# A change to a kernel

A Trainium2 kernel in Tile for eight cores. Each change is traced through the code before it is run; then its result is given, and at the end why.

## The inputs

From the reference program:

~~~python
kernel_name = 'mk_decoder_postln_d1_seqx_r8_51a411'
~~~

The reference program's inputs, by name, type and shape, before any split over the cores:

~~~text
x: bfloat16 [4, 256, 256]
ctx_512: bfloat16 [4, 256, 64]
L0_attn_Wq: bfloat16 [256, 256]
L0_attn_Wk: bfloat16 [256, 64]
L0_attn_Wv: bfloat16 [256, 64]
L0_attn_Wo: bfloat16 [256, 256]
L0_xattn_W0: bfloat16 [8, 64, 32]
L0_xattn_a_self0: bfloat16 [8, 32]
L0_xattn_a_neigh0: bfloat16 [8, 32]
L0_xattn_b0: bfloat16 [8, 32]
L0_xattn_W1: bfloat16 [8, 256, 32]
L0_xattn_a_self1: bfloat16 [8, 32]
L0_xattn_a_neigh1: bfloat16 [8, 32]
L0_xattn_b1: bfloat16 [8, 32]
L0_ffn_gate_w: bfloat16 [256, 8]
L0_ffn_gate_b: bfloat16 [8]
L0_ffn_w1: bfloat16 [8, 256, 1024]
L0_ffn_b1: bfloat16 [8, 1024]
L0_ffn_w2: bfloat16 [8, 1024, 256]
L0_ffn_b2: bfloat16 [8, 256]
~~~

## The kernel

This version passes the check below.

~~~python
import numpy as np
import concourse.bass as bass
from concourse import mybir
from concourse.kernels.custom_comms.operand import DstId, remote_transfer
from concourse.libnrt import PhysicalAddress, get_dma_mask_from_physical, logical_to_physical_core_id
BF = mybir.dt.bfloat16
F32 = mybir.dt.float32
F32R = mybir.dt.float32r
U32 = mybir.dt.uint32
I32 = mybir.dt.int32
ACT = mybir.ActivationFunctionType
ALU = mybir.AluOpType
AX = mybir.AxisListType
ENG = mybir.EngineType
G8 = [list(range(8))]
ISQ = float(1.0 / np.sqrt(np.float32(8.0)))
def input_shard_spec():
    return {
        "x": (("core_a", "core_b"), None, None),
        "ctx_512": (("core_a", "core_b"), None, None),
    }
def _tables():
    theta = (1.0 / 10000.0 ** (2.0 * np.arange(4, dtype=np.float32) / 8)).astype(np.float32)
    ang = np.arange(256, dtype=np.float32)[:, None] * theta[None, :]
    cos, sin = np.cos(ang).astype(np.float32), np.sin(ang).astype(np.float32)
    pair = (np.arange(128) % 8) // 2
    sign = np.where(np.arange(128) % 2 == 0, -1.0, 1.0).astype(np.float32)
    ck, sk = cos.T[pair], sin.T[pair] * sign[:, None]
    rope = np.concatenate([ck, sk], 1)
    row = np.arange(128)
    maskj = (((row % 32) // 8)[:, None] == np.arange(4)[None, :]).astype(np.float32)
    iota = np.broadcast_to(np.arange(8, dtype=np.float32)[None], (128, 8))
    heads = ((row // 8)[:, None] == (row // 8)[None, :]).astype(np.float32)
    grp = ((row[:, None] // 4) == np.arange(8)[None, :]).astype(np.float32)
    rep = ((row[:, None] % 4) == np.arange(4)[None, :]).astype(np.float32)
    misc = np.concatenate([maskj, iota, heads, grp, rep], 1)
    causal, bias = [], []
    for r in range(2):
        causal.append((row[:, None] <= (2 * np.arange(64) + r)[None, :]).astype(np.float32))
        bias.append(np.where(np.arange(256)[None, :] <= (2 * row + r)[:, None], 0.0, -1.0e30).astype(np.float32))
    sel = np.zeros((8, 8, 128), np.float32)
    for h in range(8):
        sel[h, h] = 1.0
    c = np.ascontiguousarray
    return c(rope), c(misc), c(np.stack(causal)), c(np.stack(bias)), sel.reshape(8, 1024)
def _route(arm, rank, sender=None):
    def phys_of(r):
        return logical_to_physical_core_id(arm.logical - arm.logical % 8 + r, arm.node_id_4, trn_type="TRN2")
    phys = phys_of(rank)
    mask = get_dma_mask_from_physical(arm.pa.phys if sender is None else phys_of(sender), phys)
    pa = PhysicalAddress.from_phys(phys)
    return DstId(rid=pa.rid, pnc=pa.pnc), [e for e in range(16) if mask >> e & 1]
def _mask(engines):
    return sum(1 << e for e in engines)
def kernel(tc, ins, outs):
    nc = tc.nc
    out = outs[0]
    rope_np, misc_np, causal_np, bias_np, sel_np = _tables()
    rope_t = nc.inline_tensor(rope_np, name="tab_rope")
    misc_t = nc.inline_tensor(misc_np, name="tab_misc")
    causal_t = nc.inline_tensor(causal_np, name="tab_causal")
    bias_t = nc.inline_tensor(bias_np, name="tab_bias")
    sel_t = nc.inline_tensor(sel_np, name="tab_sel")
    with (
        tc.tile_pool(name="sb", bufs=1) as sb,
        tc.tile_pool(name="wk", bufs=3) as wk,
        tc.tile_pool(name="ps_sc", bufs=4, space=bass.MemoryType.PSUM) as ps_sc,
        tc.tile_pool(name="ps_mm", bufs=2, space=bass.MemoryType.PSUM) as ps_mm,
        tc.tile_pool(name="ps_pv", bufs=2, space=bass.MemoryType.PSUM) as ps_pv,
        tc.manual_schedule(),
    ):
        def sct(name):
            return ps_sc.tile([128, 512], F32, name=name, tag="sc")
        def mmt(name):
            return ps_mm.tile([128, 512], F32, name=name, tag="mm")
        def pvt(name):
            return ps_pv.tile([128, 512], F32, name=name, tag="pv")
        wz = sb.tile([128, 512], BF, name="wz")
        nc.vector.memset(wz[:], 0.0)
        identf = sb.tile([128, 128], F32, name="identf")
        nc.gpsimd.memset(identf[:], 0.0)
        nc.gpsimd.affine_select(out=identf[:], in_=identf[:], compare_op=ALU.not_equal, fill=1.0, base=0, pattern=[[-1, 128]], channel_multiplier=1)
        ident = sb.tile([128, 128], BF, name="ident")
        nc.gpsimd.tensor_copy(ident[:], identf[:])
        warm = pvt("warm")
        for _ in range(7):
            nc.tensor.matmul(warm[:], lhsT=wz[:, 0:128], rhs=wz[:], start=True, stop=True)
        x_sb = sb.tile([128, 2, 256], BF, name="x_sb")
        nc.sync.dma_start(out=x_sb[:], in_=ins["x"][0].rearrange("(t p) d -> p t d", p=128))
        wkk = sb.tile([128, 2, 64], BF, name="wkk")
        nc.scalar.dma_start(out=wkk[:], in_=ins["L0_attn_Wk"].rearrange("(k p) n -> p k n", p=128))
        wq = sb.tile([128, 2, 256], BF, name="wq")
        nc.scalar.dma_start(out=wq[:], in_=ins["L0_attn_Wq"].rearrange("(k p) n -> p k n", p=128))
        rope = sb.tile([128, 2, 256], F32, name="rope")
        nc.sync.dma_start(out=rope[:], in_=rope_t[:, :].rearrange("p (s n) -> p s n", s=2))
        misc = sb.tile([128, misc_np.shape[1]], F32, name="misc")
        nc.scalar.dma_start(out=misc[:], in_=misc_t[:, :])
        maskj = misc[:, 0:4]
        iota8 = misc[:, 4:12]
        heads = misc[:, 12:140]
        grp8 = misc[0:32, 140:148]
        rep4 = misc[0:32, 148:152]
        wv = sb.tile([128, 2, 64], BF, name="wv")
        nc.scalar.dma_start(out=wv[:], in_=ins["L0_attn_Wv"].rearrange("(k p) n -> p k n", p=128))
        pe_par = nc.tensor.snap(nc.tensor.partition_id() % 2)
        dve_par = nc.vector.snap(nc.vector.partition_id() % 2)
        dve_opar = nc.vector.snap(1 - dve_par)
        sp_par = nc.sync.snap(nc.sync.partition_id() % 2)
        sp_opar = nc.sync.snap(1 - sp_par)
        cmask = sb.tile([128, 64], F32, name="cmask")
        nc.sync.dma_start(out=cmask[:], in_=causal_t[bass.ds(sp_par, 1), :, :].rearrange("a p f -> (a p) f"))
        ctx = sb.tile([128, 2, 64], BF, name="ctx")
        ctx_src = ins["ctx_512"][0].rearrange("(i two) d -> i two d", two=2)
        nc.sync.dma_start(out=ctx[:, 0, :], in_=ctx_src[:, bass.ds(sp_par, 1), :])
        nc.sync.dma_start(out=ctx[:, 1, :], in_=ctx_src[:, bass.ds(sp_opar, 1), :])
        w0 = sb.tile([64, 8, 32], BF, name="w0")
        nc.sync.dma_start(out=w0[:], in_=ins["L0_xattn_W0"].rearrange("h f o -> f h o"))
        def bload(key, rows, n):
            t = sb.tile([rows, n], BF, name="bc_" + key)
            ap = ins[key][:]
            if len(ins[key].shape) == 2:
                ap = ap.rearrange("h o -> (h o)")
            nc.sync.dma_start(out=t[:], in_=ap.rearrange("(a n) -> a n", a=1).broadcast_to([rows, n]))
            return t
        as0 = bload("L0_xattn_a_self0", 64, 256)
        an0 = bload("L0_xattn_a_neigh0", 64, 256)
        b0r = bload("L0_xattn_b0", 1, 256)
        xq = sb.tile([128, 256], BF, name="xq")
        nc.sync.dma_start(out=xq[:], in_=ins["x"][0].rearrange("(i two) d -> i two d", two=2)[:, bass.ds(sp_par, 1), :])
        selr = sb.tile([8, 8, 128], F32R, name="selr")
        nc.sync.dma_start(out=selr[:].bitcast(F32), in_=sel_t[:, :].rearrange("k (h n) -> k h n", h=8))
        wo = sb.tile([64, 4, 256], BF, name="wo")
        wo_src = ins["L0_attn_Wo"].rearrange("(g j d) n -> j g d n", g=8, j=4)
        for j in range(4):
            nc.sync.dma_start(out=wo[:, j, :], in_=wo_src[j])
        w1g = sb.tile([128, 2, 8, 32], BF, name="w1g")
        for k in range(2):
            nc.sync.dma_start(out=w1g[:, k], in_=ins["L0_xattn_W1"][:, 128 * k:128 * k + 128, :].rearrange("h f o -> f h o"))
        as1 = bload("L0_xattn_a_self1", 128, 256)
        an1 = bload("L0_xattn_a_neigh1", 128, 256)
        b1r = bload("L0_xattn_b1", 1, 256)
        gb = bload("L0_ffn_gate_b", 128, 8)
        gw = sb.tile([128, 2, 8], BF, name="gw")
        nc.sync.dma_start(out=gw[:], in_=ins["L0_ffn_gate_w"].rearrange("(k p) e -> p k e", p=128))
        fb1 = sb.tile([64, 128], BF, name="fb1")
        nc.sync.dma_start(out=fb1[:], in_=ins["L0_ffn_b1"].rearrange("e (b p) -> (e b) p", p=128))
        fb2 = sb.tile([8, 256], BF, name="fb2")
        nc.sync.dma_start(out=fb2[:], in_=ins["L0_ffn_b2"][:, :])
        cbias = sb.tile([128, 256], F32, name="cbias")
        nc.sync.dma_start(out=cbias[:], in_=bias_t[bass.ds(sp_par, 1), :, :].rearrange("a p f -> (a p) f"))
        fw1 = sb.tile([128, 8, 2, 1024], BF, name="fw1")
        fw2 = sb.tile([128, 8, 8, 256], BF, name="fw2")
        for e in range(8):
            nc.sync.dma_start(out=fw1[:, e], in_=ins["L0_ffn_w1"][e].rearrange("(k p) f -> p k f", p=128))
            nc.sync.dma_start(out=fw2[:, e], in_=ins["L0_ffn_w2"][e].rearrange("(b p) d -> p b d", p=128))
        nc.scalar.preload_act_table_set("natural_log_exp_and_others")
        vpad = sb.tile([128, 2, 8 * 144], F32R, name="vpad", tag="vpad")
        nc.gpsimd.memset(vpad[:].bitcast(F32), 0.0)
        vdiag = vpad[:].rearrange("p b (g c) -> p b g c", c=144)
        nc.gpsimd.memset(vdiag[:, :, :, 64:72].bitcast(F32), 1.0)
        eps_t = sb.tile([128, 1], F32, name="eps_t")
        nc.gpsimd.memset(eps_t[:], 1e-5)
        ones_r = sb.tile([1, 128], BF, name="ones_r")
        nc.gpsimd.memset(ones_r[:], 1.0)
        ones_c = sb.tile([128, 1], F32, name="ones_c")
        nc.gpsimd.memset(ones_c[:], 1.0)
        identp = sb.tile([128, 128], F32R, name="identp")
        nc.gpsimd.tensor_scalar(identp[:], identf[:], 0.8, None, op0=ALU.mult)
        identn = sb.tile([128, 128], F32R, name="identn")
        nc.gpsimd.tensor_scalar(identn[:], identf[:], -0.8, None, op0=ALU.mult)
        wkr = sb.tile([128, 2, 2, 256], BF, name="wkr")
        wk_src = wkk[:].rearrange("p k (g d) -> p (k g) d", g=8)[:, :, None, :].broadcast_to([128, 16, 4, 8])
        wk_src2 = wkk[:].rearrange("p k (g n two) -> p (k g) n two", g=8, two=2)
        nc.vector.tensor_copy(wkr[:, 0].rearrange("p k (g r d) -> p (k g) r d", g=8, r=4), wk_src)
        wk_dst = wkr[:, 1].rearrange("p k (g r n two) -> p (k g) r n two", g=8, r=4, two=2)
        for i in range(2):
            nc.vector.tensor_copy(wk_dst[:, :, :, :, i], wk_src2[:, :, None, :, 1 - i].broadcast_to([128, 16, 4, 4]))
        wqs = sb.tile([128, 2, 256], BF, name="wqs")
        wq_p = wq[:].rearrange("p k (n two) -> p (k n) two", two=2)
        wqs_p = wqs[:].rearrange("p k (n two) -> p (k n) two", two=2)
        for i in range(2):
            nc.scalar.copy(wqs_p[:, :, i], wq_p[:, :, 1 - i])
        xT = sb.tile([128, 2, 256], BF, name="xT")
        for k in range(2):
            tp = ps_mm.tile([128, 256], BF, name="tp", tag="mm")
            for t in range(2):
                nc.tensor.transpose(tp[:, 128 * t:128 * t + 128], x_sb[:, t, 128 * k:128 * k + 128], ident[:])
            nc.vector.tensor_copy(xT[:, k, :], tp[:])
        xTo = xT[:].rearrange("p k (i two) -> p k two i", two=2)
        rope_own = rope[:].rearrange("p s (i two) -> p s two i", two=2)
        kT = sb.tile([128, 2, 256], F32R, name="kT")
        qr = sb.tile([128, 2, 128], F32, name="qr")
        qbd = sb.tile([128, 2, 4, 128], F32R, name="qbd", tag="qbd")
        kps, qps = [], []
        def proj(b):
            kp = mmt("kp") if b == 0 else pvt("kp")
            qp = mmt("qp") if b == 0 else pvt("qp")
            kps.append(kp)
            qps.append(qp)
            for i in range(2):
                for k in range(2):
                    nc.tensor.matmul(kp[:, 256 * i:256 * i + 256], lhsT=wkr[:, i, k, 128 * b:128 * b + 128], rhs=xT[:, k, :], start=(k == 0), stop=(k == 1))
            for i, w in ((0, wq), (1, wqs)):
                for k in range(2):
                    nc.tensor.matmul(qp[:, 128 * i:128 * i + 128], lhsT=w[:, k, 128 * b:128 * b + 128], rhs=xTo[:, k, bass.ds(pe_par, 1), :], start=(k == 0), stop=(k == 1))
        def rotate(b):
            kt = wk.tile([128, 2, 256], F32, name="kt", bufs=2)
            nc.vector.tensor_tensor(kt[:].rearrange("p s n -> p (s n)"), kps[b][:], rope[:].rearrange("p s n -> p (s n)"), op=ALU.mult)
            nc.gpsimd.tensor_tensor(kT[:, b, :], kt[:, 0, :], kt[:, 1, :], op=ALU.add)
            qt = wk.tile([128, 2, 128], F32, name="qt", bufs=2)
            nc.vector.tensor_tensor(qt[:].rearrange("p s (a n) -> p s a n", a=1), qps[b][:, 0:256].rearrange("p (s a n) -> p s a n", s=2, a=1), rope_own[:, :, bass.ds(dve_par, 1), :], op=ALU.mult)
            nc.vector.tensor_tensor(qr[:, b], qt[:, 0, :], qt[:, 1, :], op=ALU.add)
            for j in range(4):
                if j < 2 or (b == 1 and j < 3):
                    nc.vector.tensor_scalar(qbd[:, b, j, :], qr[:, b], maskj[:, j:j + 1], None, op0=ALU.mult)
                elif b == 0:
                    nc.scalar.activation(qbd[:, b, j, :], qr[:, b], ACT.Copy, scale=maskj[:, j:j + 1])
                else:
                    nc.gpsimd.tensor_scalar(qbd[:, b, j, :], qr[:, b], maskj[:, j:j + 1], None, op0=ALU.mult)
        proj(0)
        proj(1)
        vp = qps[1]
        for t in range(2):
            for k in range(2):
                nc.tensor.matmul(vp[:, 256 + 64 * t:320 + 64 * t], lhsT=xT[:, k, 128 * t:128 * t + 128], rhs=wv[:, k, :], start=(k == 0), stop=(k == 1))
        rotate(0)
        cm4 = cmask[:, None, :].broadcast_to([128, 4, 64])
        def qk(b, t):
            res = []
            for gi in range(4):
                sc = sct("sc")
                rows = slice(32 * gi, 32 * gi + 32)
                if t == 0:
                    nc.tensor.matmul(sc[:], lhsT=kT[rows, b, 0:128], rhs=qbd[rows, b].rearrange("p j q -> p (j q)"), start=True, stop=True, tile_position=(32 * gi, 0))
                else:
                    nc.tensor.matmul(sc[:, 0:256].rearrange("p (j q) -> p j q", j=4), lhsT=kT[rows, b, 128:256], rhs=qbd[rows, b, :, 64:128], start=True, stop=True, tile_position=(32 * gi, 0))
                res.append(sc)
            return res
        def expo(t, scs):
            w = 128 if t == 0 else 64
            pts = []
            for gi in range(4):
                pt = wk.tile([128, 4, w], F32R, name=f"pt{t}", tag=f"pt{t}", bufs=6)
                nc.scalar.activation(pt[:], scs[gi][:, 0:4 * w].rearrange("p (j q) -> p j q", j=4), ACT.Exp, scale=ISQ)
                pts.append(pt)
            return pts
        def mask(t, pts):
            for gi in range(4):
                eng = nc.gpsimd if (t == 1 and gi % 2) else nc.vector
                eng.tensor_tensor(pts[gi][:, :, 0:64], pts[gi][:, :, 0:64].bitcast(F32), cm4, op=ALU.mult)
        def pv_acc(b, t, pts):
            for gi, pt in enumerate(pts):
                g = 4 * b + gi
                lhs = vpad[:, t, 136 * g:136 * g + 128]
                if t == 0:
                    nc.tensor.matmul(pvs[0][:, 0:256].rearrange("p (j q) -> p j q", j=4), lhsT=lhs, rhs=pt[:, :, 0:64], start=(g == 0), stop=(g == 7))
                    nc.tensor.matmul(pvs[1][:, 0:256].rearrange("p (j q) -> p j q", j=4), lhsT=lhs, rhs=pt[:, :, 64:128], start=(g == 0), stop=False)
                else:
                    nc.tensor.matmul(pvs[1][:, 0:256].rearrange("p (j q) -> p j q", j=4), lhsT=lhs, rhs=pt[:], start=False, stop=(g == 7))
        oT = sb.tile([64, 4, 128], F32R, name="oT")
        def normalise(half):
            src = pvs[half]
            lns = wk.tile([64, 256], F32, name="lns", tag="pt1", bufs=6)
            nc.scalar.activation(lns[:], src[64:128, 0:256], ACT.Ln)
            rs = wk.tile([64, 256], F32, name="rs", tag="pt1", bufs=6)
            nc.scalar.activation(rs[:], lns[:], ACT.Exp, scale=-1.0)
            nc.vector.tensor_tensor(oT[:, :, 64 * half:64 * half + 64], src[0:64, 0:256].rearrange("p (j q) -> p j q", j=4), rs[:].rearrange("p (j q) -> p j q", j=4), op=ALU.mult)
        s00 = qk(0, 0)
        p00 = expo(0, s00)
        rotate(1)
        for t in range(2):
            nc.vector.tensor_copy(vdiag[:, t, :, 0:8], vp[:, 256 + 64 * t:320 + 64 * t].rearrange("p (g d) -> p g d", g=8))
        pvs = [pvt("pva"), pvt("pvb")]
        tmp0 = sb.tile([64, 2, 8, 32], F32, name="tmp0")
        for i, a in enumerate((as0, an0)):
            nc.gpsimd.tensor_tensor(tmp0[:, i], w0[:], a[:].rearrange("p (h o) -> p h o", h=8), op=ALU.mult)
        wor = sb.tile([64, 4, 256], F32R, name="wor")
        nc.gpsimd.tensor_copy(wor[:], wo[:])
        s10 = qk(1, 0)
        mask(0, p00)
        p10 = expo(0, s10)
        ctp = ps_mm.tile([64, 2, 128], BF, name="ctp", tag="mm")
        for r in range(2):
            nc.tensor.transpose(ctp[:, r, :], ctx[:, r, :], ident[:])
        pv_acc(0, 0, p00)
        s01 = qk(0, 1)
        mask(0, p10)
        p01 = expo(1, s01)
        pv_acc(1, 0, p10)
        s11 = qk(1, 1)
        mask(1, p01)
        p11 = expo(1, s11)
        cT = sb.tile([64, 2, 128], BF, name="cT")
        nc.vector.tensor_copy(cT[:], ctp[:])
        cTr = sb.tile([64, 2, 128], F32R, name="cTr")
        nc.vector.tensor_copy(cTr[:], ctp[:])
        pv_acc(0, 1, p01)
        mask(1, p11)
        normalise(0)
        wsn0 = sb.tile([64, 16], F32R, name="wsn0")
        with nc.allow_low_precision("fp32r operand"):
            nc.vector.tensor_reduce(wsn0[:], tmp0[:].rearrange("p s h o -> p (s h) o"), axis=AX.X, op=ALU.add)
        kmx = sb.tile([128, 2], F32, name="kmx")
        qmx = sb.tile([128, 2], F32, name="qmx")
        nc.vector.tensor_reduce(qmx[:], qr[:], axis=AX.X, op=ALU.max, apply_absolute_value=True)
        nc.vector.tensor_reduce(kmx[:], kT[:].bitcast(F32), axis=AX.X, op=ALU.max, apply_absolute_value=True)
        nc.vector.tensor_tensor(qmx[:], qmx[:], kmx[:], op=ALU.mult)
        pv_acc(1, 1, p11)
        bdp = mmt("bdp")
        nc.tensor.matmul(bdp[:, 0:2], lhsT=heads, rhs=qmx[:], start=True, stop=True)
        okf = sb.tile([128, 2], F32, name="okf")
        nc.vector.tensor_scalar(okf[:], bdp[:, 0:2], float(np.float32(60.0 / ISQ)), None, op0=ALU.is_le)
        okp = mmt("okp")
        nc.tensor.matmul(okp[0:1, 0:2], lhsT=ones_c[:], rhs=okf[:], start=True, stop=True)
        oki = sb.tile([1, 1], I32, name="oki")
        nc.vector.tensor_reduce(oki[:], okp[0:1, 0:2], axis=AX.X, op=ALU.min)
        stp = mmt("stp")
        nc.tensor.matmul(stp[:, 0:8], lhsT=cTr[:, 0, :], rhs=wsn0[:, 0:8], start=True, stop=True)
        ttp = mmt("ttp")
        nc.tensor.matmul(ttp[0:8, 0:256], lhsT=wsn0[:, 8:16], rhs=cTr[:].rearrange("p r n -> p (r n)"), start=True, stop=True)
        s0 = sb.tile([128, 2, 8], F32, name="s0")
        t0 = sb.tile([8, 256], F32R, name="t0")
        okv = nc.values_load(oki[0:1, 0:1], engines=[ENG.PE, ENG.Activation, ENG.DVE], min_val=0, max_val=128)
        nc.vector.tensor_copy(t0[:], ttp[0:8, 0:256])
        nc.vector.tensor_copy(s0[:, 0], stp[:, 0:8])
        nc.vector.tensor_scalar(s0[:, 1], stp[:, 0:8], -1.0, None, op0=ALU.mult)
        w1r = sb.tile([128, 2, 272], F32R, name="w1r")
        nc.gpsimd.tensor_copy(w1r[:, :, 0:256], w1g[:].rearrange("p k h o -> p k (h o)"))
        tmp1 = sb.tile([128, 2, 2, 256], F32, name="tmp1")
        for i, a in enumerate((as1, an1)):
            for k in range(2):
                nc.gpsimd.tensor_tensor(tmp1[:, k, i, :], w1g[:, k].rearrange("p h o -> p (h o)"), a[:], op=ALU.mult)
        def spread(banks, r, t):
            w = 256 if r is None else 128
            for h in range(8):
                c = 256 * (h % 2) + 128 * (r or 0)
                nc.tensor.matmul(banks[h // 2][:, c:c + w], lhsT=selr[:, h, :], rhs=t, start=(h % 2 == 0 and not r), stop=False, skip_group_check=True)
        def bend(h, banks, sv, A, act, c0=0, c1=256):
            src = banks[h // 2][:, 256 * (h % 2) + c0:256 * (h % 2) + c1]
            if act:
                nc.scalar.activation(A[:, h, c0:c1], src, ACT.Relu, bias=sv[:, 1, h:h + 1], scale=-1.0)
            else:
                nc.vector.tensor_scalar(A[:, h, c0:c1], src, sv[:, 0, h:h + 1], 0.0, op0=ALU.add, op1=ALU.min)
        def addback(h, banks, A, act):
            dst = banks[h // 2][:, 256 * (h % 2):256 * (h % 2) + 256]
            nc.tensor.matmul(dst, lhsT=(identp if act else identn)[:], rhs=A[:, h, :], start=False, stop=True, skip_group_check=True)
        normalise(1)
        A0 = sb.tile([128, 8, 256], F32R, name="A0", tag="A")
        wide = tc.alloc_semaphore("wide")
        with tc.If(okv < 128):
            fb = sb.tile([128, 2048], F32, name="fb", tag="A")
            fs = fb[:, 0:1024].rearrange("p (j n) -> p j n", j=4)
            ft = fb[:, 0:512].rearrange("p (j q) -> p j q", j=4)
            sel32 = fb[0:32, 1024:2048].bitcast(F32R).rearrange("p (g n) -> p g n", g=8)
            mx = sb.tile([128, 32], F32, name="mx")
            mbd = wk.tile([32, 4, 128], F32R, name="mbd", tag="pt0", bufs=6)
            fe = wk.tile([128, 4, 128], F32R, name="fe", tag="pt0", bufs=6)
            fl = wk.tile([64, 256], F32, name="fl", tag="pt1", bufs=6)
            fp0, fp1 = mmt("fp0"), mmt("fp1")
            finished = {}
            with tc.tile_critical(name="wide", done=finished):
                count = [0]
                def step(eng, ops):
                    if count[0]:
                        eng.wait_ge(wide, count[0])
                    for what, a, kw in ops:
                        last = getattr(eng, what)(*a, **kw)
                    last.then_inc(wide, 1)
                    count[0] += 1
                def op(what, *a, **kw):
                    return (what, a, kw)
                V, S, T = nc.vector, nc.scalar, nc.tensor
                step(V, [op("tensor_copy", sel32, grp8[:, :, None].broadcast_to([32, 8, 128]))])
                for g in range(8):
                    rows = slice(32 * (g % 4), 32 * (g % 4) + 32)
                    step(T, [
                        op("matmul", (fp0, fp1)[j // 2][:, 256 * (j % 2):256 * (j % 2) + 256], lhsT=qbd[rows, g // 4, j, :], rhs=kT[rows, g // 4, :], start=(j % 2 == 0), stop=True, tile_position=(32 * (g % 4), 0), skip_group_check=True)
                        for j in range(4)
                    ])
                    for c, fp in enumerate((fp0, fp1)):
                        step(V, [op("tensor_tensor", fs[:, 2 * c:2 * c + 2], fp[:].rearrange("p (j n) -> p j n", j=2), cbias[:, None, :].broadcast_to([128, 2, 256]), op=ALU.add)])
                    step(V, [op("tensor_reduce", mx[:, 4 * g:4 * g + 4], fs, axis=AX.X, op=ALU.max)])
                step(T, [op("transpose", fp0[0:32, 0:128], mx[:], identf[:])])
                step(V, [op("scalar_tensor_tensor", mbd[:], fp0[0:32, None, 0:128].broadcast_to([32, 4, 128]), -1.0, rep4[:, :, None].broadcast_to([32, 4, 128]), op0=ALU.mult, op1=ALU.mult)])
                for t in range(2):
                    q0, w = 64 * t, 128 - 64 * t
                    for g in range(8):
                        b, rows = g // 4, slice(32 * (g % 4), 32 * (g % 4) + 32)
                        sc = fp1[:, 0:4 * w].rearrange("p (j q) -> p j q", j=4)
                        step(T, [
                            op("matmul", sc, lhsT=sel32[:, g, :], rhs=mbd[:, :, q0:128], start=True, stop=False),
                            op("matmul", sc, lhsT=kT[rows, b, 128 * t:128 * t + 128], rhs=qbd[rows, b, :, q0:128], start=False, stop=True, tile_position=(32 * (g % 4), 0)),
                        ])
                        step(V, [op("tensor_scalar", ft[:, :, 0:w], sc, 0.0, None, op0=ALU.min)])
                        step(S, [op("activation", fe[:, :, 0:w], ft[:, :, 0:w], ACT.Exp, scale=ISQ)])
                        step(V, [op("tensor_tensor", fe[:, :, 0:64], fe[:, :, 0:64].bitcast(F32), cm4, op=ALU.mult)])
                        lhs = vpad[:, t, 136 * g:136 * g + 128]
                        hi = pvs[1][:, 0:256].rearrange("p (j q) -> p j q", j=4)
                        if t == 0:
                            step(T, [
                                op("matmul", pvs[0][:, 0:256].rearrange("p (j q) -> p j q", j=4), lhsT=lhs, rhs=fe[:, :, 0:64], start=(g == 0), stop=(g == 7)),
                                op("matmul", hi, lhsT=lhs, rhs=fe[:, :, 64:128], start=(g == 0), stop=False),
                            ])
                        else:
                            step(T, [op("matmul", hi, lhsT=lhs, rhs=fe[:, :, 0:64], start=False, stop=(g == 7))])
                for half in range(2):
                    step(S, [op("activation", fl[:], pvs[half][64:128, 0:256], ACT.Ln)])
                    step(S, [op("activation", fl[:], fl[:], ACT.Exp, scale=-1.0)])
                    step(V, [op("tensor_tensor", oT[:, :, 64 * half:64 * half + 64], pvs[half][0:64, 0:256].rearrange("p (j q) -> p j q", j=4), fl[:].rearrange("p (j q) -> p j q", j=4), op=ALU.mult)])
                finished[(wide, count[0])] = [fb, mx, mbd, fe, fl, fp0, fp1, pvs[0], pvs[1], oT]
        yp = mmt("yp")
        for j in range(4):
            nc.tensor.matmul(yp[:, 0:256], lhsT=oT[:, j, :], rhs=wor[:, j, :], start=(j == 0), stop=(j == 3))
        def ln_stats(src, nm):
            st = sb.tile([128, 6], F32, name="st" + nm)
            nc.vector.bn_stats(st[:], src)
            mv = sb.tile([128, 2], F32, name="mv" + nm)
            nc.vector.bn_aggr(mv[:], st[:])
            lv = sb.tile([128, 1], F32, name="lv" + nm)
            nc.scalar.activation(lv[:], mv[:, 1:2], ACT.Ln, bias=eps_t[:])
            rstd = sb.tile([128, 1], F32, name="rstd" + nm)
            nc.scalar.activation(rstd[:], lv[:], ACT.Exp, scale=-0.5)
            return mv, rstd
        def layernorm(dst, src, nm):
            mv, rstd = ln_stats(src, nm)
            nc.vector.tensor_scalar(dst, src, mv[:, 0:1], rstd[:], op0=ALU.subtract, op1=ALU.mult)
        banks0 = [sct("tb") for _ in range(4)]
        spread(banks0, None, t0[:])
        for h in range(6):
            bend(h, banks0, s0, A0, True)
        for h in range(6):
            addback(h, banks0, A0, True)
        x1p = sb.tile([128, 256], F32, name="x1p")
        nc.vector.tensor_tensor(x1p[:], yp[:, 0:256], xq[:], op=ALU.add)
        x1 = sb.tile([128, 256], F32, name="x1")
        mv1, rstd1 = ln_stats(x1p[:], "1")
        for h in range(6, 8):
            bend(h, banks0, s0, A0, False)
        for h in range(6, 8):
            addback(h, banks0, A0, False)
        nc.vector.tensor_scalar(x1[:], x1p[:], mv1[:, 0:1], rstd1[:], op0=ALU.subtract, op1=ALU.mult)
        mk = sb.tile([128, 2, 128], F32, name="mk")
        x1v = x1[:].rearrange("p (i two) -> p two i", two=2)
        for i, par in enumerate((dve_par, dve_opar)):
            nc.vector.tensor_scalar(mk[:, i:i + 1, :], x1v[:, bass.ds(par, 1), :], 1.0, 1e10, op0=ALU.subtract, op1=ALU.mult)
        mkf = mk[:].rearrange("p r i -> p (r i)")
        feat0 = sb.tile([128, 2, 8, 66], BF, name="feat0")
        nc.gpsimd.memset(feat0[:, :, :, 32:33], 1.0)
        for r in range(2):
            fp = mmt("fp")
            nc.tensor.matmul(fp[:, 0:256], lhsT=cT[:, r, :], rhs=w0[:].rearrange("p h o -> p (h o)"), start=True, stop=False)
            nc.tensor.matmul(fp[:, 0:256], lhsT=ones_r[:], rhs=b0r[:], start=False, stop=True)
            fs0 = wk.tile([128, 8, 32], F32, name="fs0", tag="pt1", bufs=6)
            nc.scalar.copy(fs0[:], fp[:, 0:256].rearrange("p (h o) -> p h o", h=8))
            nc.gpsimd.tensor_copy(feat0[:, r, :, 0:32], fs0[:])
            nc.gpsimd.tensor_tensor(feat0[:, r, :, 33:65], fs0[:], feat0[:, r, :, 0:32], op=ALU.subtract)
        def gat(l, banks, feats, sv, A, finish):
            nm = sb.tile([128, 8], F32, name=f"nm{l}")
            P = sb.tile([128, 8, 256], BF, name=f"P{l}", tag="P")
            e = sb.tile([128, 9, 256], F32, name=f"e{l}", tag="vpad")
            pos = {}
            def t_op(h):
                nc.vector.tensor_tensor_reduce(out=e[:, h, :], in0=banks[h // 2][:, 256 * (h % 2):256 * (h % 2) + 256], in1=mkf, scale=-1.0, scalar=3.0e38, op0=ALU.add, op1=ALU.min, accum_out=nm[:, h:h + 1])
            def e_op(h):
                nc.scalar.activation(P[:, h, :], e[:, h, :], ACT.Exp, bias=nm[:, h:h + 1], scale=-1.0)
            def p_op(hp, act):
                ptp = ps_pv.tile([128, 2, 2, 128], BF, name="ptp", tag="pv")
                for hh in range(2):
                    for r in range(2):
                        nc.tensor.transpose(ptp[:, hh, r, :], P[:, 2 * hp + hh, 128 * r:128 * r + 128], ident[:])
                PT = wk.tile([128, 2, 2, 128], BF, name="PT", tag="PT")
                if act:
                    nc.scalar.copy(PT[:], ptp[:])
                else:
                    nc.vector.tensor_copy(PT[:], ptp[:])
                half = hp // 2
                if hp % 2 == 0:
                    pos[half] = mmt("po")
                pov = pos[half][:, 0:132].rearrange("p (h c) -> p h c", h=4)
                for hh in range(2):
                    h4 = 2 * (hp % 2) + hh
                    h = 2 * hp + hh
                    for r in range(2):
                        nc.tensor.matmul(pov[:, h4, :], lhsT=PT[:, hh, r, :], rhs=feats[r][:, h, 0:33], start=(h4 == 0 and r == 0), stop=False, skip_group_check=True)
                        nc.tensor.matmul(pov[:, h4, 0:32], lhsT=PT[:, hh, r, :], rhs=feats[r][:, h, 33:65], start=False, stop=(r == 1), skip_group_check=True)
            zs = {}
            def finish_a(half):
                pov = pos[half][:, 0:132].rearrange("p (h c) -> p h c", h=4)
                rc = sb.tile([128, 4, 1], F32, name=f"rc{l}{half}")
                nc.vector.reciprocal(rc[:], pov[:, :, 32:33])
                z = sb.tile([128, 128], F32, name=f"z{l}{half}")
                nc.vector.tensor_tensor(z[:].rearrange("p (h o) -> p h o", h=4), pov[:, :, 0:32], rc[:].broadcast_to([128, 4, 32]), op=ALU.mult)
                ex = sb.tile([128, 128], F32, name=f"ex{l}{half}")
                nc.scalar.activation(ex[:], z[:], ACT.Exp)
                zs[half] = (z, ex)
            def finish_b(half):
                z, ex = zs[half]
                nc.vector.tensor_scalar(z[:], z[:], 0.0, None, op0=ALU.max)
                nc.vector.scalar_tensor_tensor(z[:], ex[:], 1.0, z[:], op0=ALU.min, op1=ALU.add)
                finish(half, z)
            if l == 0:
                for h in range(8):
                    t_op(h)
                    e_op(h)
                    if h % 2 and h > 4:
                        p_op((h - 5) // 2, False)
                p_op(2, False)
                with nc.allow_low_precision("fp32r operand"):
                    nc.vector.tensor_reduce(w1r[:, 0, 256:272], tmp1[:, 0].rearrange("p s (h o) -> p (s h) o", h=8), axis=AX.X, op=ALU.add)
                p_op(3, False)
                with nc.allow_low_precision("fp32r operand"):
                    nc.vector.tensor_reduce(w1r[:, 1, 256:272], tmp1[:, 1].rearrange("p s (h o) -> p (s h) o", h=8), axis=AX.X, op=ALU.add)
            else:
                acts = [False, True] * 4
                own, new = (0, 128), (128, 256)
                for h in range(8):
                    bend(h, banks, sv, A, acts[h], *own)
                spread(banks, 1, t1n[:])
                for h in range(4):
                    bend(h, banks, sv, A, acts[h], *new)
                for h in range(4):
                    addback(h, banks, A, acts[h])
                t_op(0)
                t_op(1)
                for h in range(4, 8):
                    bend(h, banks, sv, A, acts[h], *new)
                for h in range(4, 8):
                    addback(h, banks, A, acts[h])
                for h in range(8):
                    if h > 1:
                        t_op(h)
                    e_op(h)
                    if h % 2 and h > 4:
                        p_op((h - 5) // 2, False)
                p_op(2, False)
                p_op(3, False)
            finish_a(0)
            finish_a(1)
            finish_b(0)
            finish_b(1)
        hT = sb.tile([128, 2, 128], F32R, name="hT")
        def fin0(half, h):
            hTp = mmt("hTp")
            nc.tensor.transpose(hTp[:, 0:128], h[:], identf[:])
            nc.vector.tensor_scalar(hT[:, half, :], hTp[:, 0:128], -1.0, None, op0=ALU.add)
        gat(0, banks0, [feat0[:, 0], feat0[:, 1]], s0, A0, fin0)
        t1p = mmt("t1p")
        for k in range(2):
            nc.tensor.matmul(t1p[0:8, 0:128], lhsT=w1r[:, k, 264:272], rhs=hT[:, k, :], start=(k == 0), stop=(k == 1))
        t1o = sb.tile([8, 128], F32R, name="t1o")
        nc.vector.tensor_copy(t1o[:], t1p[0:8, 0:128])
        f1p = mmt("f1p")
        nc.tensor.matmul(f1p[:, 0:256], lhsT=ones_r[:], rhs=b1r[:], start=True, stop=False, skip_group_check=True)
        for k in range(2):
            nc.tensor.matmul(f1p[:, 0:272], lhsT=hT[:, k, :], rhs=w1r[:, k, :], start=False, stop=(k == 1), skip_group_check=True)
        s1 = sb.tile([128, 2, 8], F32, name="s1")
        f1o = sb.tile([128, 8, 66], BF, name="f1o")
        nc.gpsimd.memset(f1o[:, :, 32:33], 1.0)
        nc.gpsimd.memset(f1o[:, :, 65:66], 0.0)
        f1v = f1p[:, 0:256].rearrange("p (h o) -> p h o", h=8)
        nc.scalar.copy(f1o[:, :, 0:32], f1v)
        nc.vector.tensor_copy(s1[:, 0], f1p[:, 256:264])
        nc.vector.tensor_scalar(s1[:, 1], f1p[:, 256:264], -1.0, None, op0=ALU.mult)
        nc.vector.tensor_tensor(f1o[:, :, 33:65], f1v, f1o[:, :, 0:32], op=ALU.subtract)
        banks1 = [sct("tb") for _ in range(4)]
        spread(banks1, 0, t1o[:])
        f1n = sb.tile([128, 8, 66], BF, name="f1n")
        t1n = sb.tile([8, 128], F32R, name="t1n")
        with tc.collective(replica_groups=G8, shared_outs=[t1n[:], f1n[:]], sems=3) as cc:
            passed = cc.remote_sem_update_broadcast(cc.sems[2]).ins
            for arm in tc.SwitchCoreId([ENG.Pool], n=512):
                dst, eng = _route(arm, (arm.logical % 8) ^ 1)
                cc.remote_dma_fused([remote_transfer(dst_ids=[dst], dma_engine_mask=_mask(eng[:8]), remote_sem=cc.sems[0].sem, src=t1o[:], dst=t1n[:])])
                cc.remote_dma_fused([remote_transfer(dst_ids=[dst], dma_engine_mask=_mask(eng), remote_sem=cc.sems[1].sem, src=f1o[:], dst=f1n[:])])
            cc.wait_inc(cc.sems[0], 8, acquire=[t1n[:]])
            cc.wait_inc(cc.sems[1], 16, acquire=[f1n[:]])
            cc.wait_inc(cc.sems[2], passed.remote_sem_inc(), block_collective=True)
        A1 = sb.tile([128, 8, 256], F32R, name="A1", tag="A")
        x2p = sb.tile([128, 256], F32, name="x2p")
        def fin1(half, h):
            nc.vector.tensor_tensor(x2p[:, 128 * half:128 * half + 128], x1[:, 128 * half:128 * half + 128], h[:], op=ALU.add)
        gat(1, banks1, [f1o[:], f1n[:]], s1, A1, fin1)
        x2 = sb.tile([128, 256], F32, name="x2")
        layernorm(x2[:], x2p[:], "2")
        nc.scalar.preload_act_table_set("gelu_apprx_tanh_and_others")
        gwf = sb.tile([128, 2, 8], F32, name="gwf")
        nc.gpsimd.tensor_copy(gwf[:], gw[:])
        b2r = sb.tile([8, 256], F32R, name="b2r")
        nc.gpsimd.tensor_copy(b2r[:], fb2[:])
        b1p = ps_mm.tile([128, 64], BF, name="b1p", tag="mm")
        nc.tensor.transpose(b1p[:], fb1[:], ident[0:64, 0:64])
        b1T = sb.tile([128, 64], F32, name="b1T")
        x2Tp = mmt("x2Tp")
        for k in range(2):
            nc.tensor.transpose(x2Tp[:, 128 * k:128 * k + 128], x2[:, 128 * k:128 * k + 128], identf[:])
        x2Tb = sb.tile([128, 2, 128], BF, name="x2Tb")
        nc.vector.tensor_copy(x2Tb[:].rearrange("p k n -> p (k n)"), x2Tp[:, 0:256])
        nc.vector.tensor_copy(b1T[:], b1p[:])
        x2T = sb.tile([128, 2, 128], F32, name="x2T")
        nc.vector.tensor_copy(x2T[:].rearrange("p k n -> p (k n)"), x2Tp[:, 0:256])
        hids = []
        def gemm1(e):
            hid = wk.tile([128, 8, 128], BF, name="hid", tag="pt0", bufs=6)
            for q in range(2):
                hp = sct("hp")
                for f in range(4):
                    fb = 4 * q + f
                    for k in range(2):
                        nc.tensor.matmul(hp[:, 128 * f:128 * f + 128], lhsT=fw1[:, e, k, 128 * fb:128 * fb + 128], rhs=x2Tb[:, k, :], start=(k == 0), stop=(k == 1))
                for f in range(4):
                    fb = 4 * q + f
                    nc.scalar.activation(hid[:, fb, :], hp[:, 128 * f:128 * f + 128], ACT.Gelu_apprx_tanh, bias=b1T[:, 8 * e + fb:8 * e + fb + 1])
            hids.append(hid)
        gemm1(0)
        lgp = mmt("lgp")
        for k in range(2):
            nc.tensor.matmul(lgp[:, 0:8], lhsT=x2T[:, k, :], rhs=gwf[:, k, :], start=(k == 0), stop=(k == 1))
        lg = sb.tile([128, 8], F32, name="lg")
        nc.vector.tensor_tensor(lg[:], lgp[:, 0:8], gb[:], op=ALU.add)
        mx8 = sb.tile([128, 8], F32, name="mx8")
        nc.vector.max(mx8[:], lg[:])
        ix8 = sb.tile([128, 8], U32, name="ix8")
        nc.vector.max_index(ix8[:], mx8[:], lg[:])
        ixf = sb.tile([128, 2], F32, name="ixf")
        nc.vector.tensor_copy(ixf[:], ix8[:, 0:2])
        dl = sb.tile([128, 1], F32, name="dl")
        nc.vector.tensor_tensor(dl[:], mx8[:, 0:1], mx8[:, 1:2], op=ALU.subtract)
        th = sb.tile([128, 1], F32, name="th")
        nc.scalar.activation(th[:], dl[:], ACT.Tanh, scale=0.5)
        wt = sb.tile([128, 2], F32, name="wt")
        nc.vector.tensor_scalar(wt[:, 0:1], th[:], 0.5, 0.5, op0=ALU.mult, op1=ALU.add)
        nc.vector.tensor_scalar(wt[:, 1:2], th[:], -0.5, 0.5, op0=ALU.mult, op1=ALU.add)
        oh = sb.tile([128, 2, 8], F32, name="oh")
        for k in range(2):
            nc.vector.tensor_scalar(oh[:, k, :], iota8, ixf[:, k:k + 1], wt[:, k:k + 1], op0=ALU.is_equal, op1=ALU.mult)
        comb = sb.tile([128, 8], F32, name="comb")
        nc.vector.tensor_tensor(comb[:], oh[:, 0, :], oh[:, 1, :], op=ALU.add)
        gemm1(1)
        gemm1(2)
        cbp = mmt("cbp")
        nc.tensor.transpose(cbp[0:8, 0:128], comb[:], identf[:])
        cbT = sb.tile([8, 128], F32R, name="cbT")
        nc.vector.tensor_copy(cbT[:], cbp[0:8, 0:128])
        yb = mmt("yb")
        nc.tensor.matmul(yb[:, 0:256], lhsT=cbT[:], rhs=b2r[:], start=True, stop=True)
        acc = sb.tile([128, 256], F32, name="acc")
        nc.vector.tensor_tensor(acc[:], yb[:, 0:256], x2[:], op=ALU.add)
        for e in range(8):
            if e < 5:
                gemm1(e + 3)
            if e == 5:
                nc.scalar.preload_act_table_set("natural_log_exp_and_others")
            ye = mmt("ye")
            for fb in range(8):
                nc.tensor.matmul(ye[:, 0:256], lhsT=hids[e][:, fb, :], rhs=fw2[:, e, fb, :], start=(fb == 0), stop=(fb == 7))
            nc.vector.scalar_tensor_tensor(acc[:], ye[:, 0:256], comb[:, e:e + 1], acc[:], op0=ALU.mult, op1=ALU.add)
        ob = sb.tile([128, 256], BF, name="ob")
        layernorm(ob[:], acc[:], "3")
        oall = sb.tile([128, 8, 256], BF, name="oall", tag="qbd")
        nc.gpsimd.memset(oall[:], 0.0)
        with tc.collective(replica_groups=G8, shared_outs=[oall[:]], sems=1) as cc:
            for arm in tc.SwitchCoreId([ENG.Pool], n=512):
                rank = arm.logical % 8
                dst, eng = _route(arm, 0)
                cc.remote_dma_fused([remote_transfer(dst_ids=[dst], dma_engine_mask=_mask(eng), remote_sem=cc.sems[0].sem, src=ob[:], dst=oall[:, rank, :])])
                if rank == 0:
                    cc.wait_inc(cc.sems[0], sum(len(_route(arm, 0, r)[1]) for r in range(8)), acquire=[oall[:]])
        nc.sync.dma_start(
            out=out.rearrange("b (i two) d -> i b (two d)", two=2),
            in_=oall[:].rearrange("p (b two) d -> p b (two d)", two=2),
        )
~~~

## The check

Each version is built for the chip and then run in the instruction-level simulator with its race detector on. The run must end, and the outputs must be finite and agree with the reference within bounds. A version can fail by a data race, a semaphore race, a deadlock, NaN or inf, wrong values, a read of memory that it has not written, or a refusal by the build. The simulator fills memory that was never written with NaN and refuses most reads of bytes that still belong to an earlier tile. Tile gives a tile its slot at its first write; tiles of one tag take their slots in the order in which the code first writes them, while other ready work may be reordered; a deadlock over slots is found when the kernel is built.

## Change 1, to the kernel above

~~~diff
--- before.py
+++ after.py
@@ -347,7 +347,7 @@
         normalise(1)
         A0 = sb.tile([128, 8, 256], F32R, name="A0", tag="A")
         wide = tc.alloc_semaphore("wide")
-        with tc.If(okv < 128):
+        with tc.If(okv < 129):
             fb = sb.tile([128, 2048], F32, name="fb", tag="A")
             fs = fb[:, 0:1024].rearrange("p (j n) -> p j n", j=4)
             ft = fb[:, 0:512].rearrange("p (j q) -> p j q", j=4)
~~~

### Trace

1. One hunk: `with tc.If(okv < 128):` becomes `with tc.If(okv < 129):`. No buffer, tag or index is edited. The branch it guards uses `fb` (tag "A"), `mx`, `mbd` and `fe` (tag "pt0"), `fl` (tag "pt1"), `fp0`/`fp1` (tag "mm"), `pvs[0]`, `pvs[1]`, `oT` and semaphore `wide`.

2. When is the branch taken? `okf` is 0 or 1 per partition, `ones_c` sums 128 of them, and `oki` is the smaller of two sums, so it lies in 0..128, as `min_val=0, max_val=128` says. At 128 the old test skips; `128 < 129` is true, so every run now enters. The softmax of `normalise(0)` and `normalise(1)` is computed and then overwritten in `oT` by the branch. The question is whether the branch is right.

3. Slots. `fb` is 2048*4 = 8192 bytes and A0 is 8*256*4 = 8192. `A0` is named first, but its first write is in `bend`, after the branch, so `fb` takes the slot first. `mbd` and `fe` are 2048 bytes like pt0, and `fl` is 1024 like pt1. `fp0` and `fp1` take the mm slots after `stp` and `ttp` are read into `s0` and `t0`. The same allocation existed before, since the branch was always built.

4. Semaphore. `step` waits for `count[0]`, and only the last op increments by one. Counts: 1 for `sel32`; 8*(1+2+1) = 32, giving 33; transpose 34; `mbd` 35; 16 trips of T,V,S,V,T = 80, giving 115; then 6, giving 121. One step is live at a time, so no wait can be met by another increment. `finished[(wide, 121)]` names the tiles written. T increments ride on the last matmul, and the Trainium skill (TensorE) states matmuls complete in program order.

5. Score maxima. At g=0, rows 0:32, j=0 starts `fp0` columns 0:256; j=1 has start=False on 256:512, whose bits j=0 cleared, so it overwrites; likewise `fp1`. At g=5, rows are 32:64 of b=1, and at g=7 rows 96:128. All four matmuls of a step share one row tile, and the next g waits for three V steps. `cbias` masks later keys, and `mx[:, 4*g:4*g+4]` fills all 32 columns by g=7. Everything read has been written.

6. Subtraction. `mbd[h,j,q]` is -max for j = h%4; `sel32[h,g,:]` is 1 for h//4 = g. The product at g=5 picks h = 20+j, the right head. `scalar_tensor_tensor` has one PSUM input and one SBUF input, which is legal.

7. Suspicion: do `sel32[:, g, :]` (K=32 at partition 0, no `tile_position`) and `kT[rows, ...]` at `(32 * (g % 4), 0)` collide? Both write `fp1` in one step without a wait. For g=0 and 4 the rows agree; at g=1 the second uses row group 32. The Trainium skill (PSUM) warns that TensorE writes from different row tiles into one bank can collide. Whether the first is a 32-row tile or a full-array matmul depends on the default position, which the printed lines do not state. `ones_r` (K=1) followed by `hT` into `f1p` also omits it, but the second there spans all rows. This stays open as the main risk.

8. Exponent. The min with 0 bounds unmasked later keys at exp 1, then `cm4` zeroes them. For t=0, `fe[:, :, 64:128]` needs no mask, since q≥64 reaches key 127. For t=1, w=64 and only columns 0:64 are written and read; key-128 ≤ 2(q-64)+r is the same mask.

9. Accumulation. `vpad[:, t, 136 * g:136 * g + 128]` puts V at column 8g and ones at 64+8g; g=7 gives 56 and 120. Both `pvs` banks restart at t=0, g=0, so the earlier sums go. Each denominator contains a term near 1, so `Ln` is finite. `fl` is reused for half 1 only after the V step of half 0. `vpad` and `qbd` are overwritten only later, by `e0` and `oall`.

10. Weighing: the values follow the stable softmax and agree with the reference, and the counted chain orders the engines. The riskiest access is the pair of matmuls into `fp1` in step 7; issue order and in-order completion favour it, but a row-tile conflict is not excluded. A pass is the likelier forecast, with a bank conflict as the main alternative.

Verdict before the run: it passes the check (chance of passing: 62 in 100).

### Result

The version failed with a data race.

~~~text
concourse.bass_interp.WorkerRaceCondition: Worker process crashed during simulation: 1 (exit code 1), 2 (exit code 1), 3 (exit code 1), 4 (exit code 1), 5 (exit code 1), 6 (exit code 1), 7 (exit code 1), 8 (exit code 1)
Worker 1 raised bass_rust.PsumBankConflict: PSUM bank conflict (core 0): PE WRITE(fp1_464) and the earlier PE WRITE(fp1_464) both use PSUM bank 5, partitions 0-31, and nothing orders them: the earlier instruction is PE instruction #148 and engine PE is only synchronized with PE instructions through #147. PSUM collision: two Tensor Engine matmuls from different row tiles (stationary operands at SBUF partitions 0 and 32, tiling mode 32x128) write the same PSUM bank quadrant (partitions 0-127 and 0-127) without ordering. The PE array runs different row tiles of one tiling mode concurrently; on tr [cut]
Prior Instruction I-573 :  PE Matmult wait:S[wide]>=40 out=[dt.float32@fp1_464_set:[[512, 128], [1, 512]]] in=[dt.float32r@mbd_460_set:[[512, 32], [1, 512]], dt.float32r@fb_458_set+1152:[[2048, 32], [1, 128]]] start_tensor_calc=True stop_tensor_calc=False tile_size=(32, 128) tile_position=(0, 0)  layer=timed_kernel
Current Instruction I-574 :  PE Matmult out=[dt.float32@fp1_464_set:[[512, 128], [1, 512]]] in=[dt.float32r@qbd_237_set+32768:[[1024, 32], [1, 512]], dt.float32r@kT_235_set+16384:[[512, 32], [1, 128]]] start_tensor_calc=False stop_tensor_calc=True tile_size=(32, 128) tile_position=(32, 0)  update:S[wide]++1 layer=timed_kernel
Prior Instruction Traceback:
File "kernel.py", line 390, in kernel
step(T, [
File "kernel.py", line 367, in step
last = getattr(eng, what)(*a, **kw)
~~~

## Trying a fix

Step 7 found this. After `S[wide]>=40`, at t=0, g=1, PE #148 (`sel32`/`mbd`, row tile 0) and the `kT`/`qbd` matmul at (32, 0) both write `fp1`, bank 5. Taking `okf < 129` exposes it. The repair here is to put a completion wait between them, for every g and t.

~~~diff
--- before.py
+++ after.py
@@ -390,4 +390,6 @@
                         step(T, [
                             op("matmul", sc, lhsT=sel32[:, g, :], rhs=mbd[:, :, q0:128], start=True, stop=False),
+                        ])
+                        step(T, [
                             op("matmul", sc, lhsT=kT[rows, b, 128 * t:128 * t + 128], rhs=qbd[rows, b, :, q0:128], start=False, stop=True, tile_position=(32 * (g % 4), 0)),
                         ])
~~~

The first matmul now increments `wide` and the second waits for that count, so its row tile starts only after the earlier write has completed. Sixteen added steps raise the final count from 121 to 137, and `finished` reads `count[0]`, so it follows. The accumulation flags are unchanged. The score-maximum steps each keep one row tile. The remaining risk is a later race or a value error in the branch that the first failure hid. Chance of passing: 85 in 100.

The patched version was refused by the build.

~~~text
[INTERNAL_ERROR] [NCC_INLA001] Unhandled exception with message: === BIR verification failed ===
Reason: Instruction output is consumed by FP32r matmult I-561 but is not rounded to FP32r
Instruction: I-474
Opcode: TensorTensor
Instruction Source: (TensorTensor: I-474)Source Kernel "test_kernel:timed_kernel"File "kernel.py",line 367
~~~

### A second try, on top of the first

This run reports no bank conflict; the refusal is another fault, which the first likely hid. The message says that FP32r matmult I-561 consumes unrounded output of TensorTensor I-474. Counting back from I-573, g=1, over one trip of 12 instructions gives I-561 as the g=0 matmul on `sel32`; eight trips of 11 before it put I-474, likely, at the first `tensor_tensor` into `fs`. `fs` is a plain F32 view of `fb`, and `sel32` is an F32R bitcast of columns 1024:2048. They do not overlap, so the verifier likely judges the whole tile. That `okv < 129` is always true and brings the branch under this test is likely too. `sel32` needs its own F32R tile. The `P` slot, 4096 bytes and first written later by `P0`, fits exactly.

~~~diff
--- before.py
+++ after.py
@@ -352,5 +352,6 @@
             fs = fb[:, 0:1024].rearrange("p (j n) -> p j n", j=4)
             ft = fb[:, 0:512].rearrange("p (j q) -> p j q", j=4)
-            sel32 = fb[0:32, 1024:2048].bitcast(F32R).rearrange("p (g n) -> p g n", g=8)
+            selw = sb.tile([32, 8, 128], F32R, name="selw", tag="P")
+            sel32 = selw[:]
             mx = sb.tile([128, 32], F32, name="mx")
             mbd = wk.tile([32, 4, 128], F32R, name="mbd", tag="pt0", bufs=6)
@@ -410,5 +411,5 @@
                     step(S, [op("activation", fl[:], fl[:], ACT.Exp, scale=-1.0)])
                     step(V, [op("tensor_tensor", oT[:, :, 64 * half:64 * half + 64], pvs[half][0:64, 0:256].rearrange("p (j q) -> p j q", j=4), fl[:].rearrange("p (j q) -> p j q", j=4), op=ALU.mult)])
-                finished[(wide, count[0])] = [fb, mx, mbd, fe, fl, fp0, fp1, pvs[0], pvs[1], oT]
+                finished[(wide, count[0])] = [fb, selw, mx, mbd, fe, fl, fp0, fp1, pvs[0], pvs[1], oT]
         yp = mmt("yp")
         for j in range(4):
~~~

`selw` is written only by a `tensor_copy` with an F32R output, and `fb` is no longer read by any FP32r matmul. `mbd`, `fe`, `kT` and `qbd` are F32R tiles with F32R writers. The tag `P` slot keeps its 4096 bytes, and `finished` makes `P0` wait for count 137. The remaining risk is that the verifier judges something other than the whole tile, or names a further operand of the branch. Chance of passing: 80 in 100.

The patched version passed the check.

The run confirms that both faults are gone while every run still enters the branch; no chip ran it. The patch cures the pair. It also waits at g=0 and 4, where both matmuls are row tile 0 and need no wait; so "for every g and t" asks too much. "Taking `okf < 129`" should name `okv`. The second try took the missing bank conflict in the refused version as a sign, but its message is from the build and tells nothing about the race; only the last run does. That the race hid the refusal is not shown either. How the verifier judges tiles stays unproven. The printed original needs the new step too.

## Why change 1 failed

The rule that decides the race is from the Trainium skill (PSUM): different row tiles may not write one PSUM bank at the same time, and software must order them. `tile_critical` leaves that order to `step`, which waits only before the first op of its list. Before the change the skip at 128 likely protected the pair. A chip would be harmed: the same page reports error 1004 at four or more fp32 columns, and these matmuls write 512 at t=0 and 256 at t=1.

The build's rule is in its message: output that an FP32r matmult consumes must be rounded to FP32r. `sel32` itself had an F32R writer. The F32 writes through `fs` went to other columns of the same tile, and the pass after `selw` was split off fits a check that does not separate columns; that reading is inferred. The same mixture stands in the original, which passed, and in change 1, which got as far as the race. Why only the first patched version was refused is not shown, and no message says that the mixture gave wrong values.

The trace in hindsight. Step 7 found the exact pair and cited the right rule, then left it open because the default position was said to be unstated. The printed code answers it. `sel32` is `fb[0:32, 1024:2048]`, so it has K=32 from partition 0, and the TensorE page says that the row position must match where the operands start. At g=1 `rows` is 32:64. The message confirms both: `tile_size=(32, 128)`, at positions (0, 0) and (32, 0).

Step 10 then let "issue order and in-order completion" outweigh the rule, although the PSUM page names the row-tile case as one that software must synchronise. The count in step 4 orders one list of `step` after another, not the ops within one list. Its totals recount correctly; in the patched version the last one is 137.

Step 3 compared the bytes of `fb` and `A0` but not the dtypes inside `fb`: F32 scores in one half and an F32R operand in the other. The build's refusal names that mixture by its two instructions.

To carry over. When a change makes a dormant manually synchronised branch run, check every pair of matmuls issued without a wait between them into one PSUM bank, taking each row tile from the operands' start partitions and their number of rows. Program order on TensorE does not cover different row tiles of one tiling mode that write the same PSUM bank quadrant. What an F32R matmul consumes must be rounded to F32R (this kernel's memsets of `vpad` and its DMA of an inline table into `selr`, both through `bitcast(F32)` views, were accepted); where it shares a tile with F32 scratch the build may refuse it, and a tile of its own was accepted here.
